# A change to a kernel

A Trainium2 kernel in raw Bass. Each change is traced through the code before it is run; then its result is given, and at the end why.

## The inputs

From the reference program:

~~~python
kernel_name = 'mk_xattn_seq_d2_seqx_r4_0e3ea5'
~~~

The reference program's inputs, by name, type and shape:

~~~text
x: float32 [8, 256, 512]
ctx_2048: float32 [8, 256, 512]
mask_1x1xSxS2_fc1: float32 [1, 1, 256, 256]
mask_Bx1xSxS2_ff1: float32 [8, 1, 256, 256]
L0_xattn_ln1_w: float32 [512]
L0_xattn_ln1_b: float32 [512]
L0_xattn_ln2_w: float32 [512]
L0_xattn_ln2_b: float32 [512]
L0_xattn_maa_x: float32 [512]
L0_xattn_maa_w: float32 [512]
L0_xattn_maa_k: float32 [512]
L0_xattn_maa_v: float32 [512]
L0_xattn_maa_r: float32 [512]
L0_xattn_maa_g: float32 [512]
L0_xattn_maa_w1: float32 [512, 160]
L0_xattn_maa_w2: float32 [5, 32, 512]
L0_xattn_time_decay: float32 [512]
L0_xattn_decay_w1: float32 [512, 64]
L0_xattn_decay_w2: float32 [64, 512]
L0_xattn_faaaa: float32 [32, 16, 1]
L0_xattn_Wr: float32 [512, 512]
L0_xattn_Wk: float32 [512, 512]
L0_xattn_Wv: float32 [512, 512]
L0_xattn_Wg: float32 [512, 512]
L0_xattn_Wo: float32 [512, 512]
L0_xattn_gn_w: float32 [512]
L0_xattn_gn_b: float32 [512]
L0_xattn_fmaa_k: float32 [512]
L0_xattn_fmaa_r: float32 [512]
L0_xattn_fWk: float32 [512, 512]
L0_xattn_fWr: float32 [512, 512]
L0_xattn_fWv: float32 [512, 512]
L1_xattn_ln1_s: float32 [512]
L1_xattn_ln1_b: float32 [512]
L1_xattn_w_qkv: float32 [512, 1536]
L1_xattn_b_qkv: float32 [1536]
L1_xattn_w_ao: float32 [512, 512]
L1_xattn_b_ao: float32 [512]
L1_xattn_ln2_s: float32 [512]
L1_xattn_ln2_b: float32 [512]
L1_xattn_w_q: float32 [512, 512]
L1_xattn_b_q: float32 [512]
L1_xattn_w_kv: float32 [512, 1024]
L1_xattn_b_kv: float32 [1024]
L1_xattn_w_co: float32 [512, 512]
L1_xattn_b_co: float32 [512]
L1_xattn_ln3_s: float32 [512]
L1_xattn_ln3_b: float32 [512]
L1_xattn_w1: float32 [512, 2048]
L1_xattn_b1: float32 [2048]
L1_xattn_w2: float32 [2048, 512]
L1_xattn_b2: float32 [512]
~~~

## The kernel

This version passes the check below. Parts that the changes do not touch are left out, as marked.

~~~python
from contextlib import ExitStack
import concourse.bass as bass
from concourse import mybir
F32 = mybir.dt.float32
F32R = mybir.dt.float32r
ALU = mybir.AluOpType
ACT = mybir.ActivationFunctionType
P = 128
B = 8
L = 256
C = 512
CT = C // P
TT = L // P
S = 16
# ... lines 15 to 19 left out
DD = 64
FF = 4 * C
# ... lines 22 to 27 stand in the diff
TIME_VECS = ["ln1_w", "ln1_b", "maa_x", "time_decay", "faaaa", "gn_w", "gn_b"]
MIXES = ["maa_w", "maa_k", "maa_v", "maa_r", "maa_g"]
CHAN_VECS = ["ln2_w", "ln2_b", "fmaa_k", "fmaa_r"]
class Count:
    def __init__(self, sem, per, ahead=0):
        self.sem, self.per, self.ahead = sem, per, ahead
    def at(self, n, k):
        return (n + self.ahead) * self.per + k
    def all(self, n):
        return (n + self.ahead + 1) * self.per
def counter(held, nc, phase):
    def make(name, per, ahead=0):
# ... lines 40 to 46 left out
def grant(eng, counts):
    for c in counts:
        if c.ahead:
            eng.sem_inc(c.sem, c.ahead * c.per)
# ... lines 51 to 53 left out
        for par in range(2):
# ... lines 55 to 61 left out
        for par in (1, 0):
# ... lines 63 to 69 left out
        for par in (1, 0):
# ... lines 71 to 75 left out
class LayerNorm:
    def __init__(self, ctx, nc, name, sem, x, x_loaded, turned, turned_free, out, out_free, scale, shift, ident, half,
                 passed, parts=1, slots=CT):
        sb = lambda tile, shape: ctx.enter_context(nc.sbuf_tensor(f"{name}_ln_{tile}", shape, F32))
        self.nc, self.x, self.x_loaded, self.passed = nc, x, x_loaded, passed
        self.turned, self.turned_free, self.out, self.out_free = turned, turned_free, out, out_free
        self.scale, self.shift, self.ident, self.half = scale, shift, ident, half
        self.stats = sb("stats", [P, TT, 6])
# ... lines 84 to 95 stand in the diff
        self.out_done = sem("ln_out_done", parts)
    def vector_moments(self, dve, n, par, with_eps=True):
        dve.wait_ge(self.x_loaded.sem, self.x_loaded.all(n))
        for t in range(TT):
            r = dve.bn_stats(self.stats[:, t, :], self.x[par][:, t, :])
        r.then_inc(self.stats_done.sem, 1)
        dve.wait_ge(self.stats_done.sem, self.stats_done.all(n))
        dve.sem_inc(self.passed.sem, 1)
        for t in range(TT):
            r = dve.bn_aggr(self.moments[:, t, :], self.stats[:, t, :])
        r.then_inc(self.moments_done.sem, 1)
        if not with_eps:
            return
        dve.wait_ge(self.moments_done.sem, self.moments_done.all(n))
        dve.tensor_scalar(self.var[:, :], self.moments[:, :, 1], EPS, None, ALU.add).then_inc(self.var_done.sem, 1)
    def gpsimd_rstd(self, pool, n):
        pool.wait_ge(self.var_done.sem, self.var_done.all(n))
        pool.tensor_tensor(self.rstd[:, :], self.var[:, :], self.half[:, 0:TT], ALU.pow).then_inc(self.rstd_done.sem, 1)
    def scalar_std(self, act, n, eps):
        act.wait_ge(self.moments_done.sem, self.moments_done.all(n))
        act.activation(self.rstd[:, :], self.moments[:, :, 1], ACT.Sqrt, bias=eps).then_inc(self.std_done.sem, 1)
# ... lines 117 to 122 stand in the diff
        for t in range(TT):
            r = dve.tensor_scalar(self.normed[:, t, :], self.x[par][:, t, :], self.moments[:, t, 0:1],
                                  self.rstd[:, t:t + 1], ALU.subtract, ALU.mult)
        r.then_inc(self.normed_done.sem, 1)
    def channels(self, part):
        return range(part * CT // self.parts, (part + 1) * CT // self.parts)
    def tensor_turn(self, pe, n, part=0):
        pe.wait_ge(self.normed_done.sem, self.normed_done.all(n))
        self.turned_free(pe, n, part)
        for t in range(TT):
            for c in self.channels(part):
                r = pe.transpose(self.turned[:, c % self.slots, t * P:(t + 1) * P],
                                 self.normed[:, t, c * P:(c + 1) * P], self.ident)
        r.then_inc(self.turned_done.sem, 1)
    def scalar_out(self, act, n, part=0, before=None):
        act.wait_ge(self.turned_done.sem, self.turned_done.at(n, part + 1))
# ... lines 139 to 142 left out
        for c in self.channels(part):
            r = act.activation(self.out(c), self.turned[:, c % self.slots, :], ACT.Identity,
                               bias=self.shift[:, c:c + 1], scale=self.scale[:, c:c + 1])
# ... lines 146 to 155 left out
    def tile(self, i):
        return self.stage[i % self.STAGES][:, :].rearrange("p (c l) -> p c l", l=self.chunks[i][3])
# ... lines 158 to 172 left out
def time_mix(nc, held, x_in, x_out, first_state, v_rows, weights):
    with ExitStack() as ctx:
        def sb(name, shape):
            return ctx.enter_context(nc.sbuf_tensor(f"tm_{name}", shape, F32))
        sem = counter(held, nc, "tm")
        w_proj = {f: sb(f"w_{f}", [P, CT, C]) for f in "vkrgo"}
# ... lines 179 to 182 left out
        w_dec1 = sb("w_dec1", [P, CT, DD])
        w_dec2 = sb("w_dec2", [DD, C])
        vecs = sb("vecs", [P, len(TIME_VECS), CT])
        fixed = sb("fixed", [P, 2, P])
        pick = sb("pick", [P, TQ, QR])
        w_sums = sb("w_sums", [P, CT, C // TQ])
# ... lines 189 to 195 stand in the diff
        unused = sb("unused", [P, 1])
        vec = {name: vecs[:, i, :] for i, name in enumerate(TIME_VECS)}
        ident, head_ones = fixed[:, 0, :], fixed[:, 1, :]
        x = [sb(f"x{i}", [P, TT, C]) for i in range(2)]
# ... lines 200 to 206 stand in the diff
        kT = [sb(f"kT{i}", [P, CT, L + 1]) for i in range(2)]
        vT = sb("vT", [P, CT, L + 1])
# ... lines 209 to 211 left out
        rkf = sb("rkf", [P, CT, L])
        now = [sb(f"now{i}", [P, CT, L]) for i in range(2)]
# ... lines 214 to 220 stand in the diff
        ps_mix, ps_proj, ps_y = bank
        ps_turn = ctx.enter_context(nc.psum_tensor("tm_ps_turn", [P, 2, L], F32))
# ... lines 223 to 228 left out
        res_loaded = sem("res_loaded", 16)
        s0_loaded = sem("s0_loaded", 16)
        v_stored = sem("v_stored", 16 * TQ, 1)
        unit_loaded = [sem(f"unit{r}_loaded", 16 * UNITS // RING) for r in range(RING)]
        x_stored = sem("x_stored", 16, 1)
        consts_done = sem("consts_done", 0)
# ... lines 235 to 238 left out
        mix_acted = sem("mix_acted", 1)
        mix_ps = sem("mix_ps", 5, 1)
        mix_scaled = sem("mix_scaled", 5, 1)
        mix_added = sem("mix_added", 5, 1)
        dec_hidden = sem("dec_hidden", 1)
        dec_acted = sem("dec_acted", 1)
        proj_ps = sem("proj_ps", 5, 1)
        proj_out = sem("proj_out", 5, 1)
        wide_done = sem("wide_done", CT, 1)
# ... lines 248 to 250 left out
        now_done = sem("now_done", 2, 1)
        now_read = sem("now_read", CT, 2)
        kv_done = sem("kv_done", UNITS, 1)
        scanned = sem("scanned", UNITS, 1)
# ... lines 255 to 259 left out
        s0_used = sem("s0_used", UNITS, 2)
        read_out = sem("read_out", UNITS, 2)
        unit_summed = sem("unit_summed", UNITS, 1)
        y_copied = sem("y_copied", 1, 1)
        y_squared = sem("y_squared", 1)
        var_ps = sem("var_ps", 1)
        std_done = sem("std_done", 1, 2)
        rstd_done = sem("rstd_done", 1)
        rstd_ps = sem("rstd_ps", 2)
        y_normed = sem("y_normed", 2, 3)
        y_scaled = sem("y_scaled", 1)
        yg_done = sem("yg_done", 1, 2)
        out_ps = sem("out_ps", 1)
# ... lines 273 to 278 stand in the diff
        def xa_free(eng, n):
            eng.wait_ge(mix_added.sem, mix_added.all(n - 1))
        ln = LayerNorm(ctx, nc, "tm", sem, x, x_loaded, ps_turn, turn_free, lambda c: xa[:, c, 1:L + 1], xa_free,
# ... lines 282 to 287 stand in the diff
        def _(sp):
            grant(sp, [x_stored, v_stored])
# ... lines 290 to 293 left out
            def load_x(n, par):
                sp.wait_ge(ln.stats_done.sem, ln.stats_done.all(n - 1))
                sp.sem_inc(passed.sem, 1)
                sp.wait_ge(ln.normed_done.sem, ln.normed_done.all(n - 2))
# ... lines 298 to 300 left out
            def load_s0(n, par):
                sp.wait_ge(s0_used.sem, s0_used.all(n - 2))
# ... lines 303 to 312 left out
            def load_unit(n, par, u):
                sp.wait_ge(unit_summed.sem, unit_summed.at(n, u + 1 - RING))
                c, h = u // 2, u % 2
                rows = v_rows[par].rearrange("(h s) l -> h (s l)", s=S)
# ... lines 317 to 355 left out
        def _(dve):
            dve.memset(half[:, :], -0.5).then_inc(consts_done.sem, 1)
            dve.memset(eps[:, :], EPS).then_inc(consts_done.sem, 1)
            dve.memset(kT[0][:, :, 0:1], 0.0).then_inc(consts_done.sem, 1)
            dve.memset(kT[1][:, :, 0:1], 0.0).then_inc(consts_done.sem, 1)
# ... lines 361 to 367 stand in the diff
                for c in range(CT):
                    r = dve.tensor_scalar(w_mix1_prev[:, c, :], w_mix1[:, c, :], vec["maa_x"][:, c:c + 1], None, ALU.mult)
                r.then_inc(w_mix_scaled.sem, 1)
                for c in range(CT):
                    r = dve.tensor_scalar(head_bonus[:, c, :], head_ones, vec["faaaa"][:, c:c + 1], None, ALU.mult)
# ... lines 373 to 376 left out
            def shifts(n):
                dve.wait_ge(ln.out_done.sem, ln.out_done.all(n))
                dve.wait_ge(mix_scaled.sem, mix_scaled.all(n - 1))
                dve.tensor_tensor(shift[:, :, :], xa[:, :, 0:L], xa[:, :, 1:L + 1], ALU.subtract)\
                   .then_inc(shift_done.sem, 1)
            def mix(n, j):
# ... lines 383 to 396 stand in the diff
                dve.scalar_tensor_tensor(gT[par][:, :, :], gT[par][:, :, :], 1.0, g_half[:, :, :], ALU.add, ALU.mult)\
                   .then_inc(g_done.sem, 1)
            def rkf_part(n, par):
                dve.wait_ge(proj_out.sem, proj_out.at(n, R))
                dve.wait_ge(now_ps.sem, now_ps.all(n - 1))
                dve.tensor_tensor(rkf[:, :, :], kT[par][:, :, 1:L + 1], rT[par][:, :, :], ALU.mult)\
                   .then_inc(rkf_done.sem, 1)
            def now_part(n, par, i):
                dve.wait_ge(now_ps.sem, now_ps.at(n, i + 1))
                dve.wait_ge(now_read.sem, now_read.all(n - 2))
                dve.tensor_tensor(now[par][:, 2 * i:2 * i + 2, :], ps_turn[:, :, :], vT[:, 2 * i:2 * i + 2, 1:L + 1], ALU.mult)\
                   .then_inc(now_done.sem, 1)
            def centre_wv():
                dve.wait_ge(wv_in.sem, 16)
                dve.tensor_reduce(w_sums[:, :, :], w_proj["v"][:, :, :].rearrange("p k (g r) -> p k g r", r=TQ),
                                  mybir.AxisListType.X, ALU.add).then_inc(wv_summed.sem, 1)
# ... lines 413 to 440 left out
            def unit_read(n, par, u):
                c = u // 2
                buf = unit[u % RING]
                dve.wait_ge(scanned.sem, scanned.at(n, u + 1))
                dve.tensor_tensor(buf[:, :, :], buf[:, :, :],
                                  rT[par][:, c, :].unsqueeze(1).broadcast_to([P, UW, L]), ALU.mult)\
                   .then_inc(read_out.sem, 1)
            def norm_rstd(n):
                dve.wait_ge(std_done.sem, std_done.all(n))
                dve.reciprocal(head_rstd[:, :], head_rstd[:, :]).then_inc(rstd_done.sem, 1)
            def norm_apply(n, i):
                dve.wait_ge(rstd_ps.sem, rstd_ps.at(n, i + 1))
                dve.tensor_tensor(y_sb[:, 2 * i:2 * i + 2, :], y_sb[:, 2 * i:2 * i + 2, :], ps_turn[:, :, :], ALU.mult)\
                   .then_inc(y_normed.sem, 1)
            def gate(n, par):
# ... lines 456 to 486 stand in the diff
                        if 1 <= u < 6:
                            mix(n + 1, u - 1)
                            add(n + 1, u - 1)
                        if u == 3:
                            centre_s0(n + 1, 1 - par)
                        if u == 6:
                            rkf_part(n + 1, 1 - par)
                        if u == 7:
                            now_part(n + 1, 1 - par, 0)
                    if second_next:
# ... lines 497 to 505 stand in the diff
                        if u == 2:
                            norm_rstd(n - 1)
                        if u == 3:
                            norm_apply(n - 1, 0)
                        if u == 4:
                            norm_apply(n - 1, 1)
# ... lines 512 to 517 stand in the diff
                    norm_apply(n, i)
                gate(n, n % 2)
            over_four_stages(dve, start, step, finish)
        @block.gpsimd
        def _(pool):
            pool.wait_ge(consts_done.sem, 7)
            def unit_kv(n, par, u):
                c, h = u // 2, u % 2
                buf = unit[u % RING]
                pool.wait_ge(unit_loaded[u % RING].sem, unit_loaded[u % RING].at(n, 16 * (u // RING + 1)))
                if u == 0:
                    pool.wait_ge(proj_out.sem, proj_out.at(n, K))
                    pool.wait_ge(s0_centred.sem, s0_centred.all(n))
                    pool.wait_ge(read_out.sem, read_out.at(n - 1, UNITS - 1))
                else:
                    pool.wait_ge(read_out.sem, read_out.at(n, u - 1))
                pool.tensor_tensor(buf[:, :, 1:L], buf[:, :, 1:L],
                                   kT[par][:, c, 1:L].unsqueeze(1).broadcast_to([P, UW, L - 1]), ALU.mult)\
                    .then_inc(kv_done.sem, 1)
                pool.tensor_copy(buf[:, :, 0:1], s0[par][:, c, h * UW:(h + 1) * UW].unsqueeze(2))\
                    .then_inc(s0_used.sem, 1)
# ... lines 539 to 541 left out
                if next_batch:
                    unit_kv(n + 1, 1 - par, 0)
# ... lines 544 to 550 stand in the diff
            def mix_tanh(n):
                act.wait_ge(mix_hidden.sem, mix_hidden.all(n))
                act.wait_ge(mix_ps.sem, mix_ps.all(n - 1))
# ... lines 554 to 556 left out
                r.then_inc(mix_acted.sem, 1)
            def v_out(n, par):
                act.wait_ge(proj_ps.sem, proj_ps.at(n, V))
                act.wait_ge(now_done.sem, now_done.all(n - 1))
                act.wait_ge(v_stored.sem, v_stored.all(n - 1))
                act.wait_ge(read_out.sem, read_out.all(n - 2))
                act.activation(vT[:, :, 1:L + 1], ps_proj[:, :, :], ACT.Copy).then_inc(proj_out.sem, 1)
            def k_out(n, par):
                act.wait_ge(proj_ps.sem, proj_ps.at(n, K))
                act.activation(kT[par][:, :, 1:L + 1], ps_proj[:, :, :], ACT.Copy).then_inc(proj_out.sem, 1)
# ... lines 567 to 578 left out
            def widen(n, c):
                act.wait_ge(proj_out.sem, proj_out.at(n, W))
                act.wait_ge(scanned.sem, scanned.at(n, 2 * c))
                act.activation(wide[:, :, 1:L], decay_e[:, c, 0:L - 1].unsqueeze(1).broadcast_to([P, 2, L - 1]),
                               ACT.Exp, scale=-1.0).then_inc(wide_done.sem, 1)
            def g_out(n, par):
                act.wait_ge(proj_ps.sem, proj_ps.at(n, G))
                act.wait_ge(yg_done.sem, yg_done.all(n - 2))
                act.wait_ge(g_done.sem, g_done.all(n - 1))
                act.activation(gT[par][:, :, :], ps_proj[:, :, :], ACT.Tanh, scale=0.5)
                act.activation(g_half[:, :, :], ps_proj[:, :, :], ACT.Copy, scale=0.5).then_inc(proj_out.sem, 1)
            def y_out(n):
                act.wait_ge(now_read.sem, now_read.all(n))
                act.wait_ge(yg_done.sem, yg_done.all(n - 1))
                act.activation(y_sb[:, :, :], ps_y[:, :, :], ACT.Copy).then_inc(y_copied.sem, 1)
            def y_square(n):
                act.wait_ge(y_copied.sem, y_copied.all(n))
                act.wait_ge(x_added.sem, x_added.all(n - 1))
# ... lines 597 to 603 stand in the diff
                act.activation(res[:, :, :], ps_mix[:, :, :].rearrange("p (t a) l -> p t (a l)", t=TT), ACT.Copy)\
                   .then_inc(x_added.sem, 1)
            def store(n):
                act.wait_ge(x_added.sem, x_added.all(n))
                act.sem_inc(passed.sem, 1)
                act.dma_start(x_out[n, :, :].rearrange("(t p) c -> p t c", p=P), res[:, :, :])\
                   .then_inc(x_stored.sem, 16)
            def norm_scale(n):
                act.wait_ge(y_normed.sem, y_normed.all(n))
                for c in range(CT):
                    r = act.activation(y_sb[:, c, :], y_sb[:, c, :], ACT.Identity,
                                       bias=vec["gn_b"][:, c:c + 1], scale=vec["gn_w"][:, c:c + 1])
                r.then_inc(y_scaled.sem, 1)
            def turned_out(n, part):
# ... lines 618 to 636 stand in the diff
                if next_batch:
                    mix_tanh(n + 1)
                widen(n, 1)
                if prev_batch:
# ... lines 641 to 646 stand in the diff
                if next_batch:
                    k_out(n + 1, 1 - par)
                if prev_batch:
# ... lines 650 to 668 stand in the diff
            def finish(n):
                y_square(n)
                norm_std(n)
                norm_scale(n)
                result_out(n)
                store(n)
            over_four_stages(act, start, step, finish)
        @block.tensor
# ... lines 677 to 685 stand in the diff
                                  start=c == 0, stop=False)
                        r = pe.matmul(ps_turn[0:hi - lo, slot, :], w_mix1_prev[:, c, lo:hi], xa[:, c, 0:L],
                                      start=False, stop=c == CT - 1)
                r.then_inc(mix_hidden.sem, 1)
            def mixer(n, j):
                if j == 0:
                    pe.wait_ge(mix_acted.sem, mix_acted.all(n))
                    pe.wait_ge(mix_scaled.sem, mix_scaled.all(n - 1))
                    pe.wait_ge(x_added.sem, x_added.all(n - 3))
                else:
                    pe.wait_ge(mix_scaled.sem, mix_scaled.at(n, j))
                f = MIXES.index(ORDER[j])
                rows = slice(f % 2 * 64, f % 2 * 64 + 64)
# ... lines 699 to 702 left out
            def project(n, j, f):
                pe.wait_ge(mix_added.sem, mix_added.at(n, j + 1))
# ... lines 705 to 718 stand in the diff
                pe.wait_ge(dec_acted.sem, dec_acted.all(n))
                for c in range(CT):
                    r = pe.matmul(ps_proj[:, c, :], w_dec2[:, c * P:(c + 1) * P], dec_act[:, :],
                                  start=True, stop=True)
                r.then_inc(proj_ps.sem, 1)
            def now_part(n, i, turned):
                if i == 0:
# ... lines 726 to 731 stand in the diff
                    r = pe.matmul(ps_turn[:, c, :], head_bonus[:, 2 * i + c, :], rkf[:, 2 * i + c, :], start=True, stop=True)
                r.then_inc(now_ps.sem, 1)
            def unit_part(n, par, u):
                c, h = u // 2, u % 2
                if u == 0:
                    pe.wait_ge(y_copied.sem, y_copied.all(n - 1))
                pe.wait_ge(read_out.sem, read_out.at(n, u + 1))
                for s in range(UW):
                    j, quad = s % TQ, (h * UW + s) // TQ
                    r = pe.matmul(ps_y[j * QR:(j + 1) * QR, c, :], pick[:, quad, :], unit[u % RING][:, s, :],
# ... lines 742 to 748 stand in the diff
                if later == 2:
                    pe.wait_ge(mix_acted.sem, mix_acted.all(n + 2))
# ... lines 751 to 758 stand in the diff
                    pe.wait_ge(rstd_done.sem, rstd_done.all(n))
# ... lines 760 to 783 stand in the diff
                project(0, 0, "v")
                mixer(0, 2)
                pe.wait_ge(proj_in.sem, 16 * 4)
                project(0, 1, "k")
                mixer(0, 3)
                decay_hidden(0)
# ... lines 790 to 814 stand in the diff
                        if u == 3:
                            project(n + 1, 1, "k")
# ... lines 817 to 819 left out
                        if u == 5:
                            project(n + 1, 3, "r")
                        if u == 7:
# ... lines 823 to 841 stand in the diff
        def sb(name, shape, dtype=F32):
            return ctx.enter_context(nc.sbuf_tensor(f"cm_{name}", shape, dtype))
        def parts(name, shape):
            return [sb(f"{name}_{part}", shape, F32R) for part in ("hi", "lo")]
        sem = counter(held, nc, "cm")
# ... lines 847 to 856 left out
        shift = sb("shift", [P, CT, L])
        mixed = {f: sb(f"x{f}", [P, CT, L]) for f in "kr"}
# ... lines 859 to 864 left out
        res = sb("res", [P, TT, C])
        ps_turn = ctx.enter_context(nc.psum_tensor("cm_ps_turn", [P, CT, L], F32))
# ... lines 867 to 872 left out
        consts_done = sem("consts_done", 0)
        x_loaded = sem("x_loaded", 16)
        res_loaded = sem("res_loaded", 16)
# ... lines 876 to 889 left out
        x_added = sem("x_added", 1, 1)
        ln = LayerNorm(ctx, nc, "cm", sem, x, x_loaded, ps_turn,
                       lambda eng, n, _: eng.wait_ge(mixed_done["r"].sem, mixed_done["r"].all(n - 1)),
                       lambda c: xc[:, c, 1:L + 1],
                       lambda eng, n: eng.wait_ge(mixed_done["r"].sem, mixed_done["r"].all(n - 1)),
                       vec["ln2_w"], vec["ln2_b"], fixed[:, 0, :], half, passed)
        ln.normed_done.ahead = 2
# ... lines 897 to 927 left out
        def _(dve):
# ... lines 929 to 935 left out
            def mix(n):
                dve.wait_ge(ln.out_done.sem, ln.out_done.all(n))
                dve.tensor_tensor(shift[:, :, :], xc[:, :, 0:L], xc[:, :, 1:L + 1], ALU.subtract)\
                   .then_inc(shift_done.sem, 1)
                dve.wait_ge(shift_done.sem, shift_done.all(n))
                for f in "kr":
                    dve.wait_ge(mixed_split[f].sem, mixed_split[f].all(n - 1))
                    for c in range(CT):
                        r = dve.scalar_tensor_tensor(mixed[f][:, c, :], shift[:, c, :], vec["fmaa_" + f][:, c:c + 1],
                                                     xc[:, c, 1:L + 1], ALU.mult, ALU.add)
                    r.then_inc(mixed_done[f].sem, 1)
# ... lines 947 to 1072 left out
def attention(nc, held, name, x_in, x_out, source, mask, weights, cross):
    with ExitStack() as ctx:
        def sb(tile, shape, dtype=F32):
            return ctx.enter_context(nc.sbuf_tensor(f"{name}_{tile}", shape, dtype))
        def ps(tile):
            return ctx.enter_context(nc.psum_tensor(f"{name}_ps_{tile}", [P, TT, L], F32))
        def parts(tile, shape):
            return [sb(f"{tile}_{part}", shape, F32R) for part in ("hi", "lo")]
        sem = counter(held, nc, name)
        PAIRS = NH // 2
        GROUPS = NH // HC
        LIVE = 4
# ... lines 1085 to 1092 left out
        ident = fixed[:, 0, :]
# ... lines 1094 to 1113 left out
        res = sb("res", [P, TT, C])
        ps_dense = [ps(f"dense{i}") for i in range(2)]
        ps_score = [ps(f"score{i}") for i in range(2)]
        ps_turn = [ps(f"turn{i}") for i in range(2)]
        ps_mixed = [ps(f"mixed{i}") for i in range(2)]
        rows = [p[:, :, :].rearrange("p t l -> p (t l)") for p in ps_dense]
# ... lines 1120 to 1125 left out
        consts_done = sem("consts_done", 0)
# ... lines 1127 to 1130 left out
        res_loaded = sem("res_loaded", 16)
# ... lines 1132 to 1161 left out
        out_ps = sem("out_ps", 2, 1)
        x_added = sem("x_added", 2, 2)
        ln = LayerNorm(ctx, nc, name, sem, x, x_loaded, None, None, None, None,
                       ln_s, ln_b, ident, half, passed, parts=2)
        ln.normed_done.ahead = 2
# ... lines 1167 to 1389 left out
        def _(act):
# ... lines 1391 to 1403 left out
            def ln_out(n, part):
# ... lines 1405 to 1407 left out
                for i in range(2):
                    c = 2 * part + i
                    r = act.activation(lnT[:, c, :], ps_mixed[1][:, i, :], ACT.Identity,
                                       bias=ln_b[:, c:c + 1], scale=ln_s[:, c:c + 1])
# ... lines 1412 to 1424 left out
            def exps(n, par, h):
# ... lines 1426 to 1429 left out
                for t in range(TT):
                    r = act.activation(prob[h % LIVE][:, t, :], low[h % LIVE][:, t, :], ACT.Exp,
                                       bias=low_min[h % LIVE][:, t:t + 1], scale=-1.0,
# ... lines 1433 to 1511 left out
        def _(pe):
# ... lines 1513 to 1525 left out
            def project(ready, w_parts, a_parts, bank, part):
                for i in range(2):
                    m = 2 * part + i
                    for c in range(CT):
                        r = split_product(pe, ps_dense[bank][:, i, :], [w[:, c, m * P:(m + 1) * P] for w in w_parts],
                                          [a[:, c, :] for a in a_parts], c == 0, c == CT - 1)
                r.then_inc(ready.sem, 1)
# ... lines 1533 to 1558 left out
            def mix(n, par, g, next_batch):
                pe.wait_ge(probT_done.sem, probT_done.at(n, HC * (g + 1)))
                if g == 0:
                    pe.wait_ge(v_out.sem, v_out.all(n))
                if g == 1 and next_batch:
                    pe.wait_ge(lnT_done.sem, lnT_done.all(n + 1))
                if g < 2:
                    pe.wait_ge(mixed_done.sem, mixed_done.at(n - 1, g + 1))
                else:
                    pe.wait_ge(raw_done.sem, raw_done.at(n, g - 1))
                for k in range(TT):
                    for j in range(HC):
                        h = HC * g + j
                        r = pe.matmul(ps_mixed[g % 2][j * HD:(j + 1) * HD, g // 2, :], v[par][:, k, h * HD:(h + 1) * HD],
                                      probT[h % TURNED][:, k, :], start=k == 0, stop=k == TT - 1)
                r.then_inc(mixed_ps.sem, 1)
# ... lines 1575 to 1659 left out
def mlp(nc, held, x_in, x_out, weights):
    GROUPS = FF // C
    CHUNKS = 2 * GROUPS
    with ExitStack() as ctx:
        def sb(name, shape, dtype=F32):
            return ctx.enter_context(nc.sbuf_tensor(f"ff_{name}", shape, dtype))
        sem = counter(held, nc, "ff")
# ... lines 1667 to 1683 left out
        ps_turn = ctx.enter_context(nc.psum_tensor("ff_ps_turn", [P, CT, L], F32))
# ... lines 1685 to 1690 left out
        consts_done = sem("consts_done", 0)
# ... lines 1692 to 1705 left out
        out_ps = sem("out_ps", GROUPS, 1)
        x_added = sem("x_added", 1, 1)
        ln = LayerNorm(ctx, nc, "ff", sem, x, x_loaded, ps_turn,
                       lambda eng, n, _: eng.wait_ge(ln_out().sem, ln_out().all(n - 1)),
                       lambda c: lnT[:, c, :],
                       lambda eng, n: eng.wait_ge(ln_done.sem, ln_done.all(n - 1)),
                       vecs[:, 0, :], vecs[:, 1, :], fixed[:, 0, :], half, passed)
        ln.out_done.ahead = 1
# ... lines 1714 to 1841 left out
        def _(act):
# ... lines 1843 to 1849 left out
            def pre_copy(n, g):
                act.wait_ge(hid_ps.sem, hid_ps.at(n, g + 1))
                act.wait_ge(gelu_done.sem, gelu_done.at(n, g - 1))
                for c in range(CT):
                    r = act.activation(pre[g % 2][:, c, :], ps_hid[g % 2][:, c, :], ACT.Identity,
                                       bias=b1[:, g * CT + c:g * CT + c + 1])
# ... lines 1856 to 1883 left out
        def _(pe):
            grant(pe, [ln.turned_done, hid_ps, out_ps])
            pe.wait_ge(first_in.sem, 16 * 3)
            def hidden(n, g):
                if g == 0:
                    pe.wait_ge(ln_done.sem, ln_done.all(n))
                pe.wait_ge(pre_done.sem, pre_done.at(n, g - 1))
                for m in range(CT):
                    cols = slice((g * CT + m) * P, (g * CT + m + 1) * P)
                    for c in range(CT):
                        r = split_product(pe, ps_hid[g % 2][:, m, :], [w[:, c, cols] for w in w1],
                                          [a[:, c, :] for a in lnT_parts], c == 0, c == CT - 1)
                r.then_inc(hid_ps.sem, 1)
            def output(n, g):
                if g == 0:
                    pe.wait_ge(x_added.sem, x_added.all(n - 1))
                pe.wait_ge(hid_done.sem, hid_done.at(n, g + 1))
                for k in range(CT):
                    for t in range(TT):
                        r = split_product(pe, ps_out[:, t, :], [a[g % 2][:, k, t * P:(t + 1) * P] for a in hid],
                                          [w[:, g * CT + k, :] for w in w2], g == 0 and k == 0,
                                          g == GROUPS - 1 and k == CT - 1)
                r.then_inc(out_ps.sem, 1)
# ... lines 1907 to 1950 left out
def fixed_matrices():
# ... lines 1952 to 1955 left out
    fixed = np.stack([np.eye(P, dtype=np.float32), head_ones], axis=1)
    q = np.arange(QR)
    pick = np.stack([(k[:, None] // S == q[None, :] // TQ) & (q[None, :] % TQ == r) for r in range(TQ)],
                    axis=1).astype(np.float32)
# ... lines 1960 to 1966 stand in the diff
    a = {k: np.asarray(v) for k, v in inputs.items()}
    def rows(w):
        return np.ascontiguousarray(w.reshape(-1, P, w.shape[1]).transpose(1, 0, 2))
# ... lines 1970 to 1990 left out
    for p, w, b, ln in (("sa", a[u + "w_qkv"], a[u + "b_qkv"], "ln1"),
                        ("ca", np.concatenate([a[u + "w_q"], a[u + "w_kv"]], axis=1),
                         np.concatenate([a[u + "b_q"], a[u + "b_kv"]]), "ln2")):
# ... lines 1994 to 2004 left out
def kernel(**inputs):
# ... lines 2006 to 2015 left out
    v_rows = [nc.dram_tensor(f"v_rows{i}", (C, L), F32, kind="Internal").ap() for i in range(2)]
# ... lines 2017 to 2019 left out
~~~

## The check

Each version is built for the chip and then run in the instruction-level simulator with its race detector on. The run must end, and the outputs must be finite and agree with the reference within bounds. A version can fail by a data race, a semaphore race, a deadlock, NaN or inf, wrong values, a read of memory that it has not written, or a refusal by the build. The simulator fills memory that was never written with NaN and refuses most reads of bytes that still belong to an earlier tile.

## Change 1, to the kernel above

~~~diff
--- before.py
+++ after.py
@@ -22,6 +22,7 @@
 EPS = 1e-5
 TQ = 4
 QR = P // TQ
+LQ = L // TQ
 UNITS = 8
 UW = S // 2
 RING = 4
@@ -84,12 +85,14 @@
         self.moments = sb("moments", [P, TT, 2])
         self.var = sb("var", [P, TT])
         self.rstd = sb("rstd", [P, TT])
+        self.offset = sb("offset", [P, TT])
         self.normed = sb("normed", [P, TT, C])
         self.stats_done = sem("ln_stats_done", 1, 1)
         self.moments_done = sem("ln_moments_done", 1)
         self.var_done = sem("ln_var_done", 1)
         self.std_done = sem("ln_std_done", 1)
         self.rstd_done = sem("ln_rstd_done", 1)
+        self.offset_done = sem("ln_offset_done", 1)
         self.normed_done = sem("ln_normed_done", 1)
         self.parts, self.slots = parts, slots
         self.turned_done = sem("ln_turned_done", parts, 1)
@@ -117,6 +120,17 @@
     def vector_rstd(self, dve, n):
         dve.wait_ge(self.std_done.sem, self.std_done.all(n))
         dve.reciprocal(self.rstd[:, :], self.rstd[:, :]).then_inc(self.rstd_done.sem, 1)
+    def vector_offset(self, dve, n):
+        dve.wait_ge(self.rstd_done.sem, self.rstd_done.all(n))
+        dve.scalar_tensor_tensor(self.offset[:, :], self.moments[:, :, 0], -1.0, self.rstd[:, :], ALU.mult, ALU.mult)\
+           .then_inc(self.offset_done.sem, 1)
+    def scalar_normalise(self, act, n, par):
+        act.wait_ge(self.offset_done.sem, self.offset_done.all(n))
+        act.wait_ge(self.turned_done.sem, self.turned_done.all(n - 1))
+        for t in range(TT):
+            r = act.activation(self.normed[:, t, :], self.x[par][:, t, :], ACT.Identity,
+                               bias=self.offset[:, t:t + 1], scale=self.rstd[:, t:t + 1])
+        r.then_inc(self.normed_done.sem, 1)
     def vector_normalise(self, dve, n, par):
         dve.wait_ge(self.rstd_done.sem, self.rstd_done.all(n))
         dve.wait_ge(self.turned_done.sem, self.turned_done.all(n - 1))
@@ -189,7 +203,7 @@
         w_means = sb("w_means", [P, CT, C // S])
         s0_sums = sb("s0_sums", [P, CT])
         head_sum = sb("head_sum", [P, CT, C // S])
-        head_out = sb("head_out", [C // S, CT, P])
+        head_out = sb("head_out", [P, CT, P])
         prev = sb("prev", [P, B, CT])
         half = sb("half", [P, TT])
         eps = sb("eps", [P, 1])
@@ -200,7 +214,7 @@
         res = sb("res", [P, TT, C])
         xa = sb("xa", [P, CT, L + 1])
         shift = sb("shift", [P, CT, L])
-        mixed = [sb(f"mixed{i}", [P, CT, L]) for i in range(2)]
+        mixed = [sb(f"mixed{i}", [P, CT, L]) for i in range(3)]
         mix_act = sb("mix_act", [P, 3, L])
         dec_act = sb("dec_act", [DD, L])
         decay_e = sb("decay_e", [P, CT, L])
@@ -214,7 +228,7 @@
         s0 = [sb(f"s0_{i}", [P, CT, S]) for i in range(2)]
         unit = [sb(f"unit{i}", [P, UW, L]) for i in range(RING)]
         y_sb = sb("y_sb", [P, CT, L])
-        head_rstd = sb("head_rstd", [C // S, L])
+        head_rstd = sb("head_rstd", [P, LQ])
         yg = sb("yg", [P, CT, L])
         y_sq = yg
         bank = [ctx.enter_context(nc.psum_tensor(f"tm_ps{i}", [P, CT, L], F32)) for i in range(3)]
@@ -273,6 +287,7 @@
         x_added = sem("x_added", 1, 3)
         def turn_free(eng, n, part):
             if part == 0:
+                eng.wait_ge(now_done.sem, now_done.all(n - 2))
                 eng.wait_ge(y_normed.sem, y_normed.all(n - 3))
             else:
                 eng.wait_ge(ln.out_done.sem, ln.out_done.at(n, 1))
@@ -282,6 +297,7 @@
                        vec["ln1_w"], vec["ln1_b"], ident, half, passed, parts=2, slots=2)
         ORDER = ["maa_v", "maa_k", "maa_w", "maa_r", "maa_g"]
         V, K, W, R, G = range(1, 6)
+        SLOT = [0, 1, 0, 1, 2]
         ln.normed_done.ahead = 2
         block = ctx.enter_context(nc.Block())
         @block.sync
@@ -361,7 +377,7 @@
             dve.memset(vT[:, :, 0:1], 0.0).then_inc(consts_done.sem, 1)
             dve.memset(wide[:, :, 0:1], 0.0).then_inc(consts_done.sem, 1)
             dve.memset(mix_act[:, :, :], 1.0).then_inc(consts_done.sem, 1)
-            grant(dve, [ln.stats_done, ln.normed_done, mix_scaled, mix_added, kv_done, scanned, s0_used, read_out, now_done,
+            grant(dve, [ln.stats_done, mix_scaled, mix_added, kv_done, scanned, s0_used, read_out, now_done,
                         g_done, yg_done, y_normed])
             def scale_weights():
                 dve.wait_ge(first_in.sem, 16 * 5)
@@ -383,14 +399,16 @@
                 dve.wait_ge(mix_ps.sem, mix_ps.at(n, j + 1))
                 if j == 0:
                     dve.wait_ge(shift_done.sem, shift_done.all(n))
+                    dve.wait_ge(proj_ps.sem, proj_ps.at(n - 1, R))
+                elif j == 4:
                     dve.wait_ge(proj_ps.sem, proj_ps.all(n - 1))
-                if j >= 2:
+                elif j >= 2:
                     dve.wait_ge(proj_ps.sem, proj_ps.at(n, j - 1))
-                dve.tensor_tensor(mixed[j % 2][:, :, :], ps_mix[:, :, :], shift[:, :, :], ALU.mult)\
+                dve.tensor_tensor(mixed[SLOT[j]][:, :, :], ps_mix[:, :, :], shift[:, :, :], ALU.mult)\
                    .then_inc(mix_scaled.sem, 1)
             def add(n, j):
                 dve.wait_ge(mix_scaled.sem, mix_scaled.at(n, j + 1))
-                dve.tensor_tensor(mixed[j % 2][:, :, :], mixed[j % 2][:, :, :], xa[:, :, 1:L + 1], ALU.add)\
+                dve.tensor_tensor(mixed[SLOT[j]][:, :, :], mixed[SLOT[j]][:, :, :], xa[:, :, 1:L + 1], ALU.add)\
                    .then_inc(mix_added.sem, 1)
             def silu(n, par):
                 dve.wait_ge(proj_out.sem, proj_out.at(n, G))
@@ -456,31 +474,31 @@
                 dve.wait_ge(y_scaled.sem, y_scaled.all(n))
                 dve.wait_ge(g_done.sem, g_done.all(n))
                 dve.tensor_tensor(yg[:, :, :], y_sb[:, :, :], gT[par][:, :, :], ALU.mult).then_inc(yg_done.sem, 1)
+            def norm_input(n):
+                ln.vector_rstd(dve, n)
+                ln.vector_offset(dve, n)
             def start():
                 ln.vector_moments(dve, 0, 0, with_eps=False)
                 scale_weights()
-                ln.vector_rstd(dve, 0)
-                ln.vector_normalise(dve, 0, 0)
+                norm_input(0)
                 shifts(0)
                 centre_wv()
                 centre_s0(0, 0)
-                ln.vector_moments(dve, 1, 1, with_eps=False)
                 mix(0, 0)
                 add(0, 0)
-                ln.vector_rstd(dve, 1)
-                ln.vector_normalise(dve, 1, 1)
-                for j in range(1, 5):
+                mix(0, 1)
+                add(0, 1)
+                ln.vector_moments(dve, 1, 1, with_eps=False)
+                for j in range(2, 5):
                     mix(0, j)
                     add(0, j)
+                norm_input(1)
             def step(n, par, prev_batch, next_batch, second_next):
                 for u in range(UNITS):
-                    if u == 0 and prev_batch:
-                        now_part(n, par, 1)
                     unit_scan(n, u)
-                    if u == 0 and not prev_batch:
-                        rkf_part(n, par)
-                        for i in range(2):
-                            now_part(n, par, i)
+                    if not prev_batch:
+                        if u == 1:
+                            rkf_part(n, par)
                     if next_batch:
                         if u == 0:
                             shifts(n + 1)
@@ -497,9 +515,9 @@
                         if u == 1:
                             ln.vector_moments(dve, n + 2, par, with_eps=False)
                         if u == 4:
-                            ln.vector_rstd(dve, n + 2)
-                        if u == 5:
-                            ln.vector_normalise(dve, n + 2, par)
+                            norm_input(n + 2)
+                    if not prev_batch and u in (1, 2):
+                        now_part(n, par, u - 1)
                     if u == 6:
                         silu(n, par)
                     if prev_batch:
@@ -512,6 +530,8 @@
                         if u == 5:
                             gate(n - 1, 1 - par)
                     unit_read(n, par, u)
+                    if u == 7 and next_batch:
+                        now_part(n + 1, 1 - par, 1)
             def finish(n):
                 norm_rstd(n)
                 for i in range(2):
@@ -544,7 +564,7 @@
             over_four_stages(pool, lambda: unit_kv(0, 0, 0), step, lambda n: None)
         @block.scalar
         def _(act):
-            grant(act, [proj_out, std_done, y_copied, wide_done, x_added])
+            grant(act, [proj_out, std_done, y_copied, wide_done, x_added, ln.normed_done])
             act.wait_ge(consts_done.sem, 7)
             act.activation(unused[:, :], eps[:, :], ACT.Sqrt)
             act.wait_ge(first_in.sem, 16 * 5)
@@ -597,7 +617,7 @@
                 act.activation(y_sq[:, :, :], y_sb[:, :, :], ACT.Square).then_inc(y_squared.sem, 1)
             def norm_std(n):
                 act.wait_ge(var_ps.sem, var_ps.all(n))
-                act.activation(head_rstd[:, :], ps_turn[0:C // S, 0, :], ACT.Sqrt, bias=eps[0:C // S, 0:1])\
+                act.activation(head_rstd[:, :], ps_turn[:, 0, 0:LQ], ACT.Sqrt, bias=eps[:, 0:1])\
                    .then_inc(std_done.sem, 1)
             def result_out(n):
                 act.wait_ge(out_ps.sem, out_ps.all(n))
@@ -618,19 +638,20 @@
                 ln.scalar_out(act, n, part, before=None if part else (xa, prev))
             def start():
                 ln.scalar_std(act, 0, eps[:, 0:1])
+                ln.scalar_normalise(act, 0, 0)
                 for part in range(2):
                     turned_out(0, part)
-                ln.scalar_std(act, 1, eps[:, 0:1])
                 mix_tanh(0)
                 v_out(0, 0)
                 k_out(0, 0)
                 decay_tanh(0)
                 decay(0)
                 widen(0, 0)
+                ln.scalar_std(act, 1, eps[:, 0:1])
+                ln.scalar_normalise(act, 1, 1)
                 r_out(0, 0)
-                turned_out(1, 0)
-                g_out(0, 0)
-                turned_out(1, 1)
+                for part in range(2):
+                    turned_out(1, part)
             def step(n, par, prev_batch, next_batch, second_next):
                 if prev_batch:
                     y_square(n - 1)
@@ -641,6 +662,7 @@
                     norm_std(n - 1)
                 if second_next:
                     ln.scalar_std(act, n + 2, eps[:, 0:1])
+                g_out(n, par)
                 if next_batch:
                     v_out(n + 1, 1 - par)
                 widen(n, 2)
@@ -650,19 +672,19 @@
                     norm_scale(n - 1)
                 if next_batch:
                     decay_tanh(n + 1)
-                    widen(n, 3)
+                if second_next:
+                    ln.scalar_normalise(act, n + 2, par)
+                widen(n, 3)
+                if next_batch:
                     decay(n + 1)
                     r_out(n + 1, 1 - par)
-                else:
-                    widen(n, 3)
                 if second_next:
                     for part in range(2):
                         turned_out(n + 2, part)
+                if next_batch:
+                    widen(n + 1, 0)
                 if prev_batch:
                     result_out(n - 1)
-                if next_batch:
-                    widen(n + 1, 0)
-                    g_out(n + 1, 1 - par)
                 y_out(n)
                 if prev_batch:
                     store(n - 1)
@@ -677,9 +699,10 @@
         def _(pe):
             grant(pe, [ln.turned_done, proj_ps, now_ps, now_read, unit_summed, mix_ps])
             pe.wait_ge(first_in.sem, 16 * 5)
-            def hidden(n):
+            def hidden(n, later):
                 pe.wait_ge(ln.out_done.sem, ln.out_done.all(n))
-                pe.wait_ge(now_done.sem, now_done.all(n - 1))
+                if later:
+                    pe.wait_ge(now_done.sem, now_done.all(n - 1))
                 for slot, lo, hi in ((0, 0, P), (1, P, P + DM)):
                     for c in range(CT):
                         pe.matmul(ps_turn[0:hi - lo, slot, :], w_mix1[:, c, lo:hi], xa[:, c, 1:L + 1],
@@ -705,14 +728,14 @@
                 pe.wait_ge(proj_out.sem, proj_out.at(n, j))
                 for m in range(CT):
                     for c in range(CT):
-                        r = pe.matmul(ps_proj[:, m, :], w_proj[f][:, c, m * P:(m + 1) * P], mixed[j % 2][:, c, :],
+                        r = pe.matmul(ps_proj[:, m, :], w_proj[f][:, c, m * P:(m + 1) * P], mixed[SLOT[j]][:, c, :],
                                       start=c == 0, stop=c == CT - 1)
                 r.then_inc(proj_ps.sem, 1)
             def decay_hidden(n):
                 pe.wait_ge(mix_added.sem, mix_added.at(n, W))
                 pe.wait_ge(proj_out.sem, proj_out.at(n, K))
                 for c in range(CT):
-                    r = pe.matmul(ps_proj[0:DD, 0, :], w_dec1[:, c, :], mixed[0][:, c, :],
+                    r = pe.matmul(ps_proj[0:DD, 0, :], w_dec1[:, c, :], mixed[SLOT[2]][:, c, :],
                                   start=c == 0, stop=c == CT - 1)
                 r.then_inc(dec_hidden.sem, 1)
             def decay_out(n):
@@ -726,6 +749,8 @@
                     pe.wait_ge(rkf_done.sem, rkf_done.all(n))
                     if turned:
                         pe.wait_ge(ln.out_done.sem, ln.out_done.all(n + 1))
+                    if turned == "mixed":
+                        pe.wait_ge(mix_acted.sem, mix_acted.all(n + 1))
                 else:
                     pe.wait_ge(now_done.sem, now_done.at(n, 1))
                 for c in range(2):
@@ -742,7 +767,7 @@
                                   start=quad == 0, stop=False)
                 r.then_inc(unit_summed.sem, 1)
                 if h == 1:
-                    pe.wait_ge(now_done.sem, now_done.at(n, u // 4 + 1))
+                    pe.wait_ge(now_done.sem, now_done.at(n, c // 2 + 1))
                     pe.matmul(ps_y[:, c, :], ident, now[par][:, c, :], start=False, stop=True).then_inc(now_read.sem, 1)
             def variance(n, later):
                 pe.wait_ge(y_squared.sem, y_squared.all(n))
@@ -751,8 +776,9 @@
                 else:
                     pe.wait_ge(now_done.sem, now_done.all(n + later))
                 for c in range(CT):
-                    r = pe.matmul(ps_turn[0:C // S, 0, :], head_sum[:, c, :], y_sq[:, c, :],
-                                  start=c == 0, stop=c == CT - 1)
+                    for q in range(TQ):
+                        r = pe.matmul(ps_turn[q * QR:(q + 1) * QR, 0, 0:LQ], head_sum[:, c, :],
+                                      y_sq[:, c, q * LQ:(q + 1) * LQ], start=c == 0, stop=c == CT - 1)
                 r.then_inc(var_ps.sem, 1)
             def spread_rstd(n, i):
                 if i == 0:
@@ -760,24 +786,27 @@
                 else:
                     pe.wait_ge(y_normed.sem, y_normed.at(n, 1))
                 for c in range(2):
-                    r = pe.matmul(ps_turn[:, c, :], head_out[:, 2 * i + c, :], head_rstd[:, :], start=True, stop=True)
+                    for q in range(TQ):
+                        r = pe.matmul(ps_turn[:, c, q * LQ:(q + 1) * LQ], head_out[q * QR:(q + 1) * QR, 2 * i + c, :],
+                                      head_rstd[q * QR:(q + 1) * QR, :], start=True, stop=True)
                 r.then_inc(rstd_ps.sem, 1)
-            def output(n, later):
-                pe.wait_ge(yg_done.sem, yg_done.all(n))
-                pe.wait_ge(res_loaded.sem, res_loaded.all(n))
-                pe.wait_ge(mix_scaled.sem, mix_scaled.all(n + later))
+            def output(n, later, t):
+                if t == 0:
+                    pe.wait_ge(yg_done.sem, yg_done.all(n))
+                    pe.wait_ge(res_loaded.sem, res_loaded.all(n))
+                    pe.wait_ge(mix_scaled.sem, mix_scaled.all(n + later))
                 out = ps_mix[:, :, :].rearrange("p (t a) l -> p t (a l)", t=TT)
-                for t in range(TT):
-                    for c in range(CT):
-                        pe.matmul(out[:, t, :], yg[:, c, t * P:(t + 1) * P], w_proj["o"][:, c, :],
-                                  start=c == 0, stop=False)
-                    r = pe.matmul(out[:, t, :], ident, res[:, t, :], start=False, stop=True)
-                r.then_inc(out_ps.sem, 1)
+                for c in range(CT):
+                    pe.matmul(out[:, t, :], yg[:, c, t * P:(t + 1) * P], w_proj["o"][:, c, :],
+                              start=c == 0, stop=False)
+                r = pe.matmul(out[:, t, :], ident, res[:, t, :], start=False, stop=True)
+                if t == TT - 1:
+                    r.then_inc(out_ps.sem, 1)
             def start():
                 for part in range(2):
                     ln.tensor_turn(pe, 0, part)
                 pe.wait_ge(weights_ready.sem, 2)
-                hidden(0)
+                hidden(0, False)
                 mixer(0, 0)
                 mixer(0, 1)
                 pe.wait_ge(wv_centred.sem, 1)
@@ -790,25 +819,26 @@
                 decay_out(0)
                 mixer(0, 4)
                 project(0, 3, "r")
+                for part in range(2):
+                    ln.tensor_turn(pe, 1, part)
                 pe.wait_ge(weights_in.sem, 16 * 5)
-                ln.tensor_turn(pe, 1, 0)
-                project(0, 4, "g")
-                ln.tensor_turn(pe, 1, 1)
             def step(n, par, prev_batch, next_batch, second_next):
                 for u in range(UNITS):
-                    if u == 0 and not prev_batch:
-                        for i in range(2):
-                            now_part(n, i, True)
                     if next_batch:
                         if u == 0:
-                            hidden(n + 1)
+                            hidden(n + 1, prev_batch)
                         if 1 <= u < 6:
                             mixer(n + 1, u - 1)
-                    if prev_batch:
-                        if u == 1:
+                    if u == 1:
+                        if prev_batch:
                             variance(n - 1, 2 if next_batch else 1)
-                        if u in (3, 4):
-                            spread_rstd(n - 1, u - 3)
+                        if not prev_batch:
+                            now_part(n, 0, "mixed")
+                        project(n, 4, "g")
+                    if not prev_batch and u == 2:
+                        now_part(n, 1, "mixed")
+                    if prev_batch and u in (3, 4):
+                        spread_rstd(n - 1, u - 3)
                     if next_batch:
                         if u == 2:
                             project(n + 1, 0, "v")
@@ -823,19 +853,19 @@
                             now_part(n + 1, 0, second_next)
                     if second_next and u == 6:
                         ln.tensor_turn(pe, n + 2, 0)
-                    if prev_batch and u == 6:
-                        output(n - 1, 2 if next_batch else 1)
+                    if prev_batch and u in (6, 7):
+                        output(n - 1, 2 if next_batch else 1, u - 6)
                     if second_next and u == 6:
                         ln.tensor_turn(pe, n + 2, 1)
                     if next_batch and u == 7:
-                        project(n + 1, 4, "g")
                         now_part(n + 1, 1, second_next)
                     unit_part(n, par, u)
             def finish(n):
                 variance(n, 0)
                 for i in range(2):
                     spread_rstd(n, i)
-                output(n, 0)
+                for t in range(TT):
+                    output(n, 0, t)
             over_four_stages(pe, start, step, finish)
 def channel_mix(nc, held, x_in, x_out, weights):
     with ExitStack() as ctx:
@@ -1960,7 +1990,7 @@
     head_sum = np.zeros((P, CT, C // S), np.float32)
     for c in range(CT):
         head_sum[k, c, c * HT + turned_head] = 1.0 / S
-    head_out = np.ascontiguousarray((head_sum > 0).astype(np.float32).transpose(2, 1, 0))
+    head_out = np.tile((head_sum > 0).astype(np.float32).transpose(2, 1, 0), (TQ, 1, 1))
     return {"fixed": fixed, "pick": pick, "head_sum": head_sum, "head_out": head_out}
 def layouts(inputs):
     import numpy as np
~~~

### Trace

1. Diff, in order.
 - `LQ = 64`.
 - LayerNorm gains `offset` [P,2], `offset_done`, `vector_offset` and `scalar_normalise`.
 - `head_out` goes from 32 to 128 partitions, and `mixed` from two buffers to three. `head_rstd` goes from [32,256] to [128,64].
 - `turn_free` gains a `now_done` wait, and `SLOT = [0,1,0,1,2]` is new.
 - The `normed_done` grant moves from DVE to ACT.
 - `mix`, `add`, `project` and `decay_hidden` index by SLOT.
 - DVE `start` and `step` are reordered, with `now_part(n+1,..,1)` now at the end of u=7.
 - ACT: `norm_std` reads 128 partitions, normalisation moves here, and `g_out(n)` moves into step n.
 - PE: `hidden(n, later)`, `project(n,4,"g")` at u=1, and the first batch's `now_part` at u=1 and u=2. `variance` and `spread_rstd` are cut in four, and `output` is split by t.
 - The host side tiles `head_out` TQ times.

2. Normalisation on ACT. Does every operand have an ordered producer? `vector_offset` waits `rstd_done.all(n)`; its moments were written before std(n), which that chain covers. It computes mean * -1.0 * rstd, so `x*rstd + offset` is the right value. `scalar_normalise` waits `offset_done.all(n)` and `turned_done.all(n-1)`. For n=0 the latter is (−1+1+1)*2 = 2, the PE grant.
 WAR: std(n+1) rewrites `rstd` behind `turned_out(n)` on ACT, whose `turned_done` wait follows PE's `normed_done` wait and so covers normalise(n). Offset(n+1) follows std_done(n+1), which follows normalise(n). Moments(n+1) on DVE comes after offset(n) in both start and step. `load_x` waits `normed_done.all(n-2)`; n=1 needs 2, covered by ACT's grant of 2. These bytes are ordered.

3. The third mixed slot. Slot 0 serves V and W, slot 1 serves K and R, slot 2 serves G. mix(n+1,0) waits `proj_ps.at(n,R)`, a count of four, so V, K, W and R have been read. j=2 waits count 1 (V) and j=3 waits count 2 (K). j=4 waits `proj_ps.all(n)`, met by G(n) at PE u=1. The `elif` leaves no slot without its reader's wait. `decay_hidden` reads `mixed[SLOT[2]]`, slot 0, where W was written.

4. Could the late G projection deadlock? PE issues G(n) at u=1 and V(n+1) at u=2. ACT issues `g_out(n)` before `v_out(n+1)`, so the count order is V,K,W,R,G as before. `g_out(n)` needs `proj_ps.at(n,5)`. PE before it runs variance(n−1), which needs `y_squared` and `mix_acted.all(n+1)`; both are earlier on ACT. `silu(n)` at DVE u=6 waits `proj_out.at(n,G)`. In start, ACT's `scalar_std(1)` needs moments(1), which DVE issues after add(0,1). `scalar_normalise(1)` needs norm_input(1) after add(0,4), and that depends on mixer(0,4) and the ACT decay already issued. The start completes.

5. `ps_turn` order by batch. Step 0: turn(1), `hidden(1, False)` after out_done(1), then `now_part(0,0,"mixed")` waiting for `rkf_done`, out_done(1) and mix_acted(1). DVE consumes it at u=1, and part 1 at u=2. turn(2,0) waits `now_done.all(0)`. Middle step 3: hidden(4) waits `now_done.all(3)`, whose second half DVE issued at the end of step 2. variance(2,2) waits mix_acted(4). Step 7: variance(6,1) waits `now_done.all(7)`, issued in step 6. The new waits keep different engines apart.

6. Does DVE's late `now_part(n+1,..,1)` wait on something behind it? It needs PE `now_part(n+1,1)` at u=7, which needs `now_done.at(n+1,1)` from DVE's earlier u=7 call. PE's `unit_part(n,7)` stands after that matmul, so nothing circles. `c // 2 + 1` at u=1,3,5,7 gives 1,1,2,2, as `u // 4 + 1` did.

7. Output split. t=0 carries the waits. t=1 at u=7 inherits them in PE order, and only t=1 increments `out_ps`. `y_square` waits `x_added.all(n-1)`, hence after both reads of yg. ACT's `widen(n+1,0)` before `result_out(n-1)` waits for scan u=7 of n, which needs widen(n,3), already issued. No cycle.

8. Variance in quarters. It writes `ps_turn[q*QR:(q+1)*QR, 0, 0:LQ]`, with the contraction over 128 rows and four column tiles. `start=c == 0` clears bank × quadrant, and each q owns one quadrant, so the interleaved groups do not clear each other. Different column tiles may share a bank, per the Trainium skill's PSUM page. Partition 32q+head, column l matches the ACT read `ps_turn[:, 0, 0:LQ]`.

9. Spread in quarters. For c=0, q=0..3 the stationary is `head_out[q*32:(q+1)*32, 2i+c, :]`, the moving operand `head_rstd[q*32:(q+1)*32, :]`, so the row tiles start at 0, 32, 64 and 96. The output is `ps_turn[:, c, q*64:(q+1)*64]` on all 128 partitions. `ps_turn` is 2*256*4 = 2048 bytes, exactly one bank. So eight matmuls in a row from four row tiles write one bank across all four quadrants.
 Does anything hold q=1 until q=0 has finished? The only waits are `rstd_done.all(n)` and `y_normed.at(n,1)` before the loops; inside there is neither a wait nor an increment until the last. The skill's PSUM page says different row tiles may not access one bank at once, that software must synchronise them, and that two such writes of one tiling mode into one bank × quadrant raise a collision. The TensorE page has row tiles about 4 ns apart and concurrent; completion in program order does not prevent overlap. The old code had one K=32 tile here. No line closes this.

10. Would values hide it? Each `start=True` clears only bits and the columns are disjoint, so executed serially the numbers are right. The fault would appear only as a bank conflict.

11. Space: `mixed` adds 4096 bytes, `head_rstd` drops 768, offset adds 8. The full total is not printed, nor is the semaphore total with one more per LayerNorm, so neither can be settled.

12. Weighing: buffers, counts and queue order hold in the printed lines. The fault left standing is step 9, first met in `spread_rstd(0, 0)` during step 1: unsynchronised row tiles writing one PSUM bank. It is present on every schedule, though it depends on the detector treating row tiles as concurrent. The forecast is a PSUM bank conflict; if the detector takes PE writes as serial, the version should pass.

Verdict before the run: it fails with a data race (chance of passing: 46 in 100).

### Result

The version failed with a data race.

~~~text
PsumBankConflict: PSUM bank conflict (core 0): PE WRITE(tm_ps_turn) and the earlier PE WRITE(tm_ps_turn) both use PSUM bank 6, partitions 0-31, and nothing orders them: the earlier instruction is PE instruction #402 and engine PE is only synchronized with PE instructions through #373. PSUM collision: two Tensor Engine matmuls from different row tiles (stationary operands at SBUF partitions 0 and 32, tiling mode 32x128) write the same PSUM bank quadrant (partitions 0-127 and 0-127) without ordering. The PE array runs different row tiles of one tiling mode concurrently; on trn2 this is NRT error 1004 (PSUM_COLLISION) at 4 or more fp32 columns per matmul and silently wrong sums at 1-2 columns.
Prior Instruction I-2757 :  PE Matmult wait:S[tm_rstd_done]>=R[PE_tmp_2652] out=[dt.float32@tm_ps_turn_set:[[512, 128], [1, 64]]] in=[dt.float32@tm_head_rstd_set:[[64, 32], [1, 64]], dt.float32@tm_head_out_set:[[512, 32], [1, 128]]] start_tensor_calc=True stop_tensor_calc=True tile_size=(32, 128) tile_position=(0, 0) 
Current Instruction I-2758 :  PE Matmult out=[dt.float32@tm_ps_turn_set+64:[[512, 128], [1, 64]]] in=[dt.float32@tm_head_rstd_set+2048:[[64, 32], [1, 64]], dt.float32@tm_head_out_set+16384:[[512, 32], [1, 128]]] start_tensor_calc=True stop_tensor_calc=True tile_size=(32, 128) tile_position=(32, 0) 
~~~

## Trying a fix

Step 9 found this in `spread_rstd`. I-2757 at `tile_position=(0, 0)` is q=0 and I-2758 at (32, 0) is q=1, both for c=0, writing bank 6 in `tm_ps_turn`. PE had synchronised only through #373, while the q=0 write is #402.

~~~diff
--- before.py
+++ after.py
@@ -280,5 +280,5 @@
         std_done = sem("std_done", 1, 2)
         rstd_done = sem("rstd_done", 1)
-        rstd_ps = sem("rstd_ps", 2)
+        rstd_ps = sem("rstd_ps", 2 * TQ)
         y_normed = sem("y_normed", 2, 3)
         y_scaled = sem("y_scaled", 1)
@@ -468,5 +468,5 @@
                 dve.reciprocal(head_rstd[:, :], head_rstd[:, :]).then_inc(rstd_done.sem, 1)
             def norm_apply(n, i):
-                dve.wait_ge(rstd_ps.sem, rstd_ps.at(n, i + 1))
+                dve.wait_ge(rstd_ps.sem, rstd_ps.at(n, TQ * (i + 1)))
                 dve.tensor_tensor(y_sb[:, 2 * i:2 * i + 2, :], y_sb[:, 2 * i:2 * i + 2, :], ps_turn[:, :, :], ALU.mult)\
                    .then_inc(y_normed.sem, 1)
@@ -786,9 +786,11 @@
                 else:
                     pe.wait_ge(y_normed.sem, y_normed.at(n, 1))
-                for c in range(2):
-                    for q in range(TQ):
+                for q in range(TQ):
+                    if q:
+                        pe.wait_ge(rstd_ps.sem, rstd_ps.at(n, TQ * i + q))
+                    for c in range(2):
                         r = pe.matmul(ps_turn[:, c, q * LQ:(q + 1) * LQ], head_out[q * QR:(q + 1) * QR, 2 * i + c, :],
                                       head_rstd[q * QR:(q + 1) * QR, :], start=True, stop=True)
-                r.then_inc(rstd_ps.sem, 1)
+                    r.then_inc(rstd_ps.sem, 1)
             def output(n, later, t):
                 if t == 0:
~~~

With q outermost, adjacent matmuls share a row tile, and PE waits for each tile's last matmul before the next tile. `rstd_ps` then counts 8 a batch: PE waits for 1, 2, 3 and 5, 6, 7, DVE for 4 and 8. The `y_normed` wait still separates the halves. No tile or semaphore is added. The risks are a left-out use of `rstd_ps` and a second fault later in the run that this early stop hid. Chance of passing: 80 in 100.

The patched version passed the check.

The run confirms that the eight-count `rstd_ps` and the waits between quarters pass the check; the patched version was not run on a chip. The patch cures the fault, because each row tile now starts only after the previous one's last write has completed. It gives up the overlap of the four row tiles, which one shared bank does not allow anyway. The quartered layout stays, and the printed code shows no other place to mend.

## Why change 1 failed

The deciding rule is on the Trainium skill's PSUM page and is repeated by the message: different row tiles may not access one bank at the same time, and software must order them. Before the change, `head_out` had only `C // S` = 32 partitions, so every matmul of `spread_rstd` came from one row tile and queue order was enough.

A chip would be harmed: the skill page measured error 1004 at 4 or more fp32 columns, and each of these matmuls has `LQ` = 64.

The trace in hindsight. The forecast of failure was right, and step 9 decided it.

One detail in step 5 is false: "Step 0: turn(1)". PE issues `ln.tensor_turn(pe, 1, part)` in `start`; step 0 turns batch 2. The ordering conclusion there stands.

The result settles step 12's doubt about whether the detector takes PE writes as serial: for writes from different row tiles of one tiling mode to the same PSUM bank quadrant, it does not. The patched version keeps the three mixed slots, the ACT normalisation, the later G projection and the quartered `variance`, so under this check the conclusions of steps 2 to 8 hold. Step 11's open space and semaphore totals are settled too: the failing version was already built and run, and the patch adds neither a buffer nor a semaphore.

To carry over. When matmuls of one tiling mode read their stationary and moving operands from different row tiles, as here where each quarter of the columns has its 32 contraction rows at another partition offset, check whether they write the same PSUM bank and quadrant with no wait or explicit drain between them; disjoint columns and in-order completion on the Tensor Engine do not make that safe. Splitting the output partitions instead, as `variance` does, gives column tiles, which may share a bank.
